# Decoder layer: attention, context-graph mixing, and capacity-limited mixture-of-experts feed-forward

A Trainium2 kernel in raw Bass, and a series of changes to it. Each change is traced through the code, then its result is given.

Each engine has its own program, and in its first phase walks the same `STEPS` list, running the stages that belong to it for four batches of 256 tokens. The PSUM areas `gen`, `proj`, `unit` and `outp` are handed over by counters: a writer claims an area after the earlier releases in `free`, and a reader waits on `full`. For routing, the tensor engine counts each token's position inside its expert, the vector engine turns the positions into slot rows, and Pool scatters token rows to `slot_dram` by indirect DMA. A second loop runs 32 expert pairs as a pipeline: transpose, gate and up, hidden, down, and a scatter to `z_dram`. The sync engine refills weights and token slots, and at the end the rows of each token are summed into `out`.

## The inputs

The reference program's inputs, by name, type and shape:

~~~text
x: float32 [4, 256, 256]
ctx_512: float32 [4, 256, 64]
L0_attn_Wqkv: float32 [768, 256]
L0_attn_Wout: float32 [256, 256]
L0_xattn_Wq: float32 [64, 64]
L0_xattn_Wk: float32 [64, 64]
L0_xattn_gamma_raw: float32 []
L0_ffn_gate_w: float32 [256, 64]
L0_ffn_bias: float32 [64]
L0_ffn_w_gate: float32 [64, 256, 96]
L0_ffn_w_up: float32 [64, 256, 96]
L0_ffn_w_down: float32 [64, 96, 256]
L0_ffn_ws_gate: float32 [256, 96]
L0_ffn_ws_up: float32 [256, 96]
L0_ffn_ws_down: float32 [96, 256]
~~~

## The kernel

This version passes the check below. Parts that the changes do not touch are left out, as marked.

~~~python
from contextlib import ExitStack
import numpy as np
import concourse.bass as bass
from concourse import mybir
F32 = mybir.dt.float32
BF16 = mybir.dt.bfloat16
I32 = mybir.dt.int32
ALU = mybir.AluOpType
ACT = mybir.ActivationFunctionType
AX = mybir.AxisListType.X
P = 128
B, S, E = 4, 256, 256
T = B * S
NT = T // P
TPB = S // P
H, D = 16, 16
DC = 64
HC = 4
TOPA = max(1, int(S * 0.3))
NE, KE, FF = 64, 6, 96
NG, KG = 8, 4
CAP = 2 * (2 * 128 * KE // NE)
CP = 64
SCALE = 2.5
NP = NE // 2
EPG = 8
PPG = EPG // 2
NSM = NE // EPG
GROUPS = ((0, 2), (2, 4), (4, 6), (6, 8))
NG2 = len(GROUPS)
RA = 8
RP = 22
ROW = 3 * E // 2
SLOTS = NE * CAP
FAR = 16384
NX = 4
NY = 8
NZ = 8
PIECES = [(t, slice(0, E)) for t in range(NT - 1)] + [(NT - 1, slice(0, E // 2)), (NT - 1, slice(E // 2, E))]
WARM = 14
EPS = 1e-5
NEG = -1e30
TERMS_Q = (0, 0, 0, 1, 1, 2)
TERMS_K = (0, 1, 2, 0, 1, 0)
KT = len(TERMS_Q) * D
HPC = P // D
STEPS = [(step[:-1] if step[0] not in "FGZ" else step[0], int(step[-1] if step[0] not in "FGZ" else step[1:])) for step in """
    A1a0 X00 A1a1 A1b0 A1c0 A2a0 X10 A1d0 A2b0 A2c0 A1b1 A1c1 A2d0 X20 A2a1 MT0 A2b1 F27 U00 U10 A2c1 A2d1 A1a2 A1d1 U20
    A1b2 F13 U30 U40 A1c2 A1d2 A2a2 U50 A2b2 F2 MS0 A1a3 ME0 MT1 F12 A2c2 U01 F8 A1b3 A2d2 U11 A1c3 A2a3 U21 F11 U31 F3
    A2b3 U41 F2 A2c3 F1 U51 MS1 ME1 F1 MT2 A2d3 F9 U02 F7 A1d3 U12 D1b0 D1a0 D1c0 F5 U22 F1 D1d0 D1e0 F1 U32 U42 F1 D20
    U52 ME2 MS2 MT3 F8 D3a0 F5 U03 F3 D1a1 F1 U13 D1b1 F1 D3b0 R0 V0 D1c1 U23 D1d1 G21 F7 G1 D1e1 U33 F4 D1a2 U43 G19
    D21 U53 MS3 P0 MT4 F10 G99 D3a1 ME3 Z6 U04 Z2 D1b2 D3b1 F9 R1 F29 Z4 D1c2 F5 G2 F1 U14 F12 D1d2 G15 U24 F16 G3 D1e2
    G17 U34 G2 F1 G99 F8 U44 P1 D22 U54 D1a3 ME4 F8 D1b3 F4 D3a2 F18 D1c3 F51 Sa0 G2 F10 Z2 D1d3 D3b2 F6 R2 G7 Z7 F8
    D1e3 G18 Z4 F22 G8 F6 P2 G6 F1 MS4 D23 Z19 D3a3 F7 G99 F1 Z6 F16 D3b3 F11 R3 Sb0 F7 Z4 Sc0 F27 Z8 F99 Z1
""".split()]
S_UNITS = [("S", 0, 0), ("S", 0, 1), ("S", 1, 0), ("S", 1, 1), ("S", 1, 2), ("S", 1, 3)]
T_UNITS = [("T", 1, 0), ("T", 0, 0), ("T", 0, 1), ("T", 1, 1), ("T", 0, 2), ("T", 0, 3)]
AREAS = {"gen": [], "proj": [], "unit": [], "out": []}
USES = {"A1b": ("gen", "xnT"), "A1d": ("gen", "v"), "D1a": ("gen", "aT"), "D1d": ("gen", "onT"), "D1e": ("gen", "att"),
        "D3a": ("gen", "x3T"), "D3b": ("gen", "lg"), "X0": ("proj", "QT"), "X1": ("proj", "KT"), "A1c": ("proj", "qk"), "D1b": ("proj", "otok"),
        "P": ("gen", "pos")}
NORMS = []
for _st, _b in STEPS:
    if _st in USES:
        AREAS[USES[_st][0]].append((USES[_st][1], _b))
    NORMS += {"A1a": [("ln1", _b)], "D1e": [("ln2", _b)], "D2": [("ln3", _b)]}.get(_st, [])
    if _st == "X2":
        AREAS["unit"] += [("sim", 0), ("sim", 1)]
    if _st == "MT" and _b >= 1:
        AREAS["gen"] += [("mT", _b - 1)]
        AREAS["out"] += [(0, _b - 1), (1, _b - 1)]
# ... lines 72 to 79 left out
def nth(area, name):
    return AREAS[area].index(name)
def decoder_kernel(nc, x, cosT, sinT, ctxT, wxT, wqkvT, woT, gamma, gate_w, bias, w_gu, w_dn, ws_gu, ws_dn, out):
    slot_dram = nc.dram_tensor("slot_rows", [SLOTS, ROW], F32, kind="Internal").ap()
    z_dram = nc.dram_tensor("expert_rows", [T * 8, E], F32, kind="Internal").ap()
    with ExitStack() as ctx:
        def sb(name, shape, dt=F32):
            return ctx.enter_context(nc.sbuf_tensor(name, shape, dt))
        def pb(name, shape):
            return ctx.enter_context(nc.psum_tensor(name, shape, F32))
        def sem(name):
            return ctx.enter_context(nc.semaphore(name))
# ... lines 92 to 121 left out
        ARENA = 31744
# ... lines 123 to 136 left out
        AT = "attention"
# ... lines 138 to 171 left out
        MO = "moe"
# ... lines 173 to 249 left out
        def filled(eng, area, name):
            eng.wait_ge(full[area], nth(area, name) + 1)
        def emptied(eng, area, name):
            n = nth(area, name)
            if area == "unit":
                eng.wait_ge(free["unit"][n % 2], n // 2 + 1)
            else:
                eng.wait_ge(free[area], n + 1)
        def unit_free(name):
            return free["unit"][nth("unit", name) % 2]
        def unit_at(name):
            return unit[:, nth("unit", name) % 2, :]
        def gate_up_weights(p):
            s = p % RP
            if s < RA:
                return ring[:, s].rearrange("p e c g f -> p e c (g f)")
            return ring2[:, s - RA, 0:8 * FF].rearrange("p (e c n) -> p e c n", e=2, c=2)
        def down_weights(p):
            s = p % RP
            return ring_dn[:, s] if s < RA else ring2[:, s - RA, 8 * FF:].rearrange("p (e n) -> p e n", e=2)
        def probs_at(key):
            return prob[:, T_UNITS.index(key), :]
        block = ctx.enter_context(nc.Block())
        @block.sync
        def _(sp):
# ... lines 275 to 288 left out
            sp.dma_start(biasb[:, :], bias.to_broadcast((P, NE))).then_inc(moe_in, 16)
            def ring_fill(p):
                sp.dma_start(gate_up_weights(p).rearrange("p e c n -> p (e c n)"), w_gu[p]).then_inc(ring_in[p % RP], 16)
                sp.dma_start(down_weights(p)[0:FF].rearrange("p e n -> p (e n)"), w_dn[p]).then_inc(ring_in[p % RP], 16)
            def stack(b, j):
                sp.wait_ge((part0, part1, part2)[j], b + 1)
                for a, dst, terms in ((0, qst, TERMS_Q), (1, kst, TERMS_K)):
                    src = parts[b % 2][:, j, 2 * a:2 * a + 2, :].rearrange("p c s -> p (c s)")
                    for n, term in enumerate(terms):
                        if term == j:
                            to = dst[b % 3][n * D:(n + 1) * D].rearrange("p (g c) s -> p g (c s)", c=2)
                            sp.dma_start(to, src).then_inc(stack_in[b], 16)
            later = {("A2d", 1): range(0, 1), ("A2d", 2): range(1, RA - 6), ("D3a", 1): range(RA - 6, RA + 5), ("D3a", 3): range(RA + 5, RP)}
            for stage, b in STEPS:
                if stage == "A2d":
# ... lines 304 to 307 left out
                    if b == B - 1:
                        sp.wait_ge(zero_ready, 1)
                        sp.dma_start(slot_dram.rearrange("(a p) w -> p a w", p=P), blank[:, :].unsqueeze(1).broadcast_to((P, SLOTS // P, ROW))).then_inc(blank_out, 16)
                        zv = z_dram.rearrange("(t p k) n -> t p k n", p=P, k=8)
                        for t in range(NT):
                            sp.dma_start(zv[t, :, 0:KE, :], zero[:, :].unsqueeze(1).broadcast_to((P, KE, E))).then_inc(z_zeroed, 16)
                if (stage, b) == ("D3a", 1):
                    filled(sp, "unit", (T_UNITS[-1], 2))
                    sp.wait_ge(adj_row, B)
                if (stage, b) == ("D3a", B - 1):
                    filled(sp, "gen", ("att", B - 1))
                for p in later.get((stage, b), ()):
                    ring_fill(p)
            def slots(g):
                if g >= NX:
                    sp.wait_ge(xt_full, PPG * (g - NX + 1))
                    sp.wait_ge(index_ready, g - NX + 1)
                for e in range(2):
                    src = slot_dram[(2 * g + e) * PPG * CAP:(2 * g + e + 1) * PPG * CAP].rearrange("(s q) w -> s (q w)", q=PPG)
                    sp.dma_start(xg[CP * e:CP * e + CAP, g % NX].rearrange("p q w -> p (q w)"), src).then_inc(slots_in[g % NX], 16)
            for k in range(KE):
                sp.wait_ge(placed[k], 16 * NT)
            for g in range(NX):
                slots(g)
            for p in range(NP):
                if p % PPG == PPG - 1 and p // PPG + NX < NSM:
                    slots(p // PPG + NX)
                if p + RP < NP:
                    sp.wait_ge(y_full, p + 1)
                    ring_fill(p + RP)
            for s in range(NY):
                sp.wait_ge(scattered[s], 16 * (NP // NY))
            zv = z_dram.rearrange("(t p k) n -> t p k n", p=P, k=8)
            ov = out.rearrange("(t p) e -> t p e", p=P)
            def rows_in(i):
                t, cols = PIECES[i]
                sp.dma_start(zin[:, i % NZ, :, cols], zv[t, :, 0:KE, cols]).then_inc(z_in[i % NZ], 16)
            for i in range(NZ):
                rows_in(i)
            for i, (t, cols) in enumerate(PIECES):
                sp.wait_ge(fin_ready, i + 1)
                sp.dma_start(ov[t, :, cols], fin[:, i % NZ, cols]).then_inc(out_done[i % NZ], 16)
                if i + NZ < len(PIECES):
                    rows_in(i + NZ)
            for s in range(NZ):
                sp.wait_ge(out_done[s], 16 * len(range(s, len(PIECES), NZ)))
        @block.tensor
        def _(pe):
            mm = nc.tensor.matmul
            def claim(area, name):
                n = nth(area, name)
                if area == "unit":
                    if n >= 2:
                        pe.wait_ge(free["unit"][n % 2], n // 2)
                elif n >= 1:
                    pe.wait_ge(free[area], n)
# ... lines 364 to 395 left out
            def project_v(b):
                claim("gen", ("v", b))
                for t in range(TPB):
                    for c in range(2):
                        last = mm(gen[:, t * E:(t + 1) * E], xnT[:, b % 2, c, t * P:(t + 1) * P], wqkv[:, c, 2 * E:3 * E], start=(c == 0), stop=(c == 1))
                last.then_inc(full["gen"], 1)
# ... lines 402 to 447 left out
            def units(n):
                def step(b):
                    if n == 0 and b >= 1:
                        emptied(pe, "gen", ("mT", b - 1))
                    if n == 0 and b < B:
                        pe.wait_ge(stack_in[b], 16 * 2 * len(TERMS_Q))
                    if b >= 1:
                        t_unit(b - 1, T_UNITS[n])
# ... lines 456 to 460 left out
            def last_outputs(b):
                if b >= 1:
                    pv(b - 1, 3)
            def adjacency_turned(b):
                claim("gen", ("aT", b))
                pe.wait_ge(adj_row, b + 1)
                for i in range(TPB):
                    for j in range(TPB):
                        last = nc.tensor.transpose(gen[:, i * S + j * P:i * S + (j + 1) * P], adj[:, TPB * b + j, i * P:(i + 1) * P], identf[:, :])
                last.then_inc(full["gen"], 1)
            def heads_by_token(b):
                claim("proj", ("otok", b))
                emptied(pe, "out", (1, b))
                for t in range(TPB):
                    for hg in range(4):
                        last = nc.tensor.transpose(proj[:, (4 * t + hg) * P:(4 * t + hg + 1) * P], oT[:, hg, t * P:(t + 1) * P], identf[:, :])
                last.then_inc(full["proj"], 1)
            def heads_by_dim(b):
                claim("gen", ("onT", b))
                emptied(pe, "proj", ("otok", b))
                for c in range(2):
                    for t in range(TPB):
                        last = nc.tensor.transpose(gen[:, (2 * c + t) * P:(2 * c + t + 1) * P], otok[:, t, c * P:(c + 1) * P], identf[:, :])
                last.then_inc(full["gen"], 1)
# ... lines 485 to 492 left out
            def transpose_x3(b):
                claim("gen", ("x3T", b))
                pe.wait_ge(x3_ready, b + 1)
                for c in range(2):
                    for t in range(TPB):
                        last = nc.tensor.transpose(gen[:, (2 * c + t) * P:(2 * c + t + 1) * P], x3[:, TPB * b + t, c * P:(c + 1) * P], identf[:, :])
                last.then_inc(full["gen"], 1)
# ... lines 500 to 508 left out
            def shared_in(n):
                claim("unit", ("sg", n))
                emptied(pe, "gen", ("x3T", 2 * n + 1))
                for g in range(2):
                    for c in range(2):
                        last = mm(unit_at(("sg", n))[0:FF, g * 512:(g + 1) * 512], wsgu[:, c, g * FF:(g + 1) * FF], x3T[:, c, n * 512:(n + 1) * 512], start=(c == 0), stop=(c == 1))
                last.then_inc(full["unit"], 1)
            def shared_out(n):
                area, to = (("unit", unit_at(("sd", 0))), ("proj", proj))[n]
                claim(area, ("sd", n))
                emptied(pe, "unit", ("sg", n))
                for j in range(4):
                    t = 4 * n + j
                    last = mm(to[:, j * E:(j + 1) * E], hsh[0:FF, t * P:(t + 1) * P], wsdn[:, :], start=True, stop=True)
                last.then_inc(full[area], 1)
            def positions(n):
                claim("gen", ("pos", n))
                pe.wait_ge(sel_ready, n + 1)
                pe.wait_ge(order_ready, 1)
                pe.wait_ge(pick_ready, 1)
                sf = selb.rearrange("p t e -> p (t e)")
                t0, t1 = GROUPS[n]
                for j in range(t1):
                    last = mm(gen[:, t0 * NE:t1 * NE], ones[:, :] if j else tri[:, :], sf[:, (NT - 1 - j + t0) * NE:(NT - 1 - j + t1) * NE], start=(j == 0), stop=(j == t1 - 1))
                last.then_inc(full["gen"], 1)
            def keep_clock(n):
                for _ in range(n):
                    mm(proj[:, 0:384], ones[:, :], ones[:, :].unsqueeze(1).broadcast_to((P, 3, P)), start=True, stop=True)
            def tokens_in(p):
                g, q = divmod(p, PPG)
                if q == 0:
                    pe.wait_ge(slots_in[g % NX], 32 * (g // NX + 1))
                if p >= 2:
                    pe.wait_ge(xt_free, p - 1)
                for c in range(2):
                    last = nc.tensor.transpose(unit[:, 0, (p % 2) * 512 + c * P:(p % 2) * 512 + (c + 1) * P], xg[:, g % NX, q, c * P:(c + 1) * P], identf[:, :])
                last.then_inc(xt_full, 1)
            def gate_up(p):
                if p == 0:
                    pe.wait_ge(moe_pads, 1)
                pe.wait_ge(xt_free, p + 1)
                pe.wait_ge(ring_in[p % RP], 32 * (p // RP + 1))
                if p >= 2:
                    pe.wait_ge(hid_ready, p - 1)
                for c in range(2):
                    for e in range(2):
                        last = mm(unit[CP * e:CP * e + CP, 1, (p % 2) * 512:(p % 2) * 512 + 2 * FF], xgT[:, p % 2, c, CP * e:CP * (e + 1)],
                                  gate_up_weights(p)[:, e, c], start=(c == 0), stop=(c == 1), tile_position=(0, CP * e))
                last.then_inc(gu_full, 1)
            def hidden(p):
                pe.wait_ge(hid_ready, p + 1)
                if p >= 1:
                    pe.wait_ge(ht_free, p)
                nc.tensor.transpose(outp[0:FF, 0:P], hid[:, p % 2, :], identf[:, :]).then_inc(ht_full, 1)
            def down(p):
                pe.wait_ge(ht_free, p + 1)
                if p >= 2:
                    pe.wait_ge(y_free, p - 1)
                for e in range(2):
                    last = mm(proj[CP * e:CP * e + CP, (p % 2) * 512:(p % 2) * 512 + E], hidT[0:FF, p % 2, CP * e:CP * (e + 1)],
                              down_weights(p)[0:FF, e, :], start=True, stop=True, tile_position=(0, CP * e))
                last.then_inc(y_full, 1)
            run = {"X0": lambda b: context_projection(0), "X1": lambda b: context_projection(1), "X2": lambda b: similarity(),
                   "A1b": transpose_norm, "A1c": project_qk, "A1d": project_v, "MT": shifts_turned, "ME": last_outputs,
                   "D1a": adjacency_turned, "D1b": heads_by_token, "D1d": heads_by_dim, "D1e": project_out,
                   "D3a": transpose_x3, "D3b": router, "Sa": shared_in, "Sc": shared_out, "P": positions, **{f"U{n}": units(n) for n in range(6)}}
            for stage, b in STEPS:
                if stage in run:
                    run[stage](b)
            positions(NG2 - 1)
            if ("Sc", 0) not in STEPS:
                shared_out(0)
            shared_in(1)
            emptied(pe, "unit", ("sd", 0))
            emptied(pe, "unit", ("sg", 1))
            pe.wait_ge(placed[KE - 3], 16 * NT)
            keep_clock(WARM)
            for p in range(NP + 3):
                if p < NP:
                    tokens_in(p)
                if 0 <= p - 1 < NP:
                    gate_up(p - 1)
                if 0 <= p - 3 < NP:
                    down(p - 3)
                if 0 <= p - 2 < NP:
                    hidden(p - 2)
            pe.wait_ge(y_free, NP)
            shared_out(1)
        @block.scalar
        def _(sc):
            steps = [0]
            act_fn = nc.scalar.activation
            def link(ins):
                steps[0] += 1
                ins.then_inc(act_step, 1)
                sc.wait_ge(act_step, steps[0])
            def copy_ctx(name, dst):
                filled(sc, "proj", (name, 0))
                nc.scalar.copy(dst, proj[:, :]).then_inc(free["proj"], 1)
            def similarity():
                sc.wait_ge(gamma_in, 16)
                act_fn(gam[:, 1:2], gam[:, 0:1], ACT.Sigmoid).then_inc(gamma_sig, 1)
                for u in range(2):
                    filled(sc, "unit", ("sim", u))
                    nc.scalar.copy(simS[:, 4 * u:4 * u + 4, :].rearrange("p t s -> p (t s)"), unit[:, u, :]).then_inc(sim_ready, 1)
                    act_fn(adj[:, 4 * u:4 * u + 4, :].rearrange("p t s -> p (t s)"), unit[:, u, :], ACT.Sigmoid,
                           scale=1.0 / (HC * (DC // HC) ** 0.5)).then_inc(free["unit"][u], 1)
            def spread(dst, src, kind, b):
                k = int(kind[2]) - 1
                sc.wait_ge(norm_ready, NORMS.index((kind, b)) + 1)
                for t in range(TPB):
                    ins = act_fn(dst[:, t, :], src[:, t, :], ACT.Identity, bias=shift[:, k, t:t + 1], scale=rstd[:, k, t:t + 1])
                return ins
            def rows_of(b):
                return res[:, TPB * b:TPB * b + TPB, :]
            def norm1(b):
                if b >= 2:
                    filled(sc, "gen", ("xnT", b - 2))
                spread(xn[:, b % 2], rows_of(b), "ln1", b).then_inc(xn_ready, 1)
            def mixing(b):
                if b == 0:
                    sc.wait_ge(gamma_ready, 1)
                sc.wait_ge(norm_ready, NORMS.index(("ln2", b)) + 1)
                for t in range(TPB):
                    ins = act_fn(mix[:, t, :], adj[:, TPB * b + t, :], ACT.Identity, bias=shift[:, 1, t:t + 1], scale=gam[:, 3:4])
                ins.then_inc(spread_ready, 1)
            def moe_input(b):
                spread(x3[:, TPB * b:TPB * b + TPB, :], rows_of(b), "ln3", b).then_inc(x3_ready, 1)
            def norm_dims(b):
                filled(sc, "gen", ("xnT", b))
                nc.scalar.copy(xnT[:, b % 2].rearrange("p c s -> p (c s)"), gen[:, :]).then_inc(free["gen"], 1)
# ... lines 640 to 646 left out
            def first_part(b):
                sc.wait_ge(roped, b + 1)
                if b >= 2:
                    sc.wait_ge(stack_in[b - 2], 16 * 2 * len(TERMS_Q))
                nc.scalar.copy(parts[b % 2][:, 0], qkc).then_inc(part0, 1)
            def second_part(b):
                sc.wait_ge(rest_ready, b + 1)
                nc.scalar.copy(parts[b % 2][:, 1], qkc).then_inc(part1, 1)
            def head_outputs(b, half):
                filled(sc, "out", (half, b))
                if b >= 1:
                    filled(sc, "proj", ("otok", b - 1))
                nc.scalar.copy(oT[:, 2 * half:2 * half + 2, :].rearrange("p g s -> p (g s)"), outp[:, :]).then_inc(free["out"], 1)
# ... lines 660 to 674 left out
            def last_outputs(m):
                if m >= 1:
                    head_outputs(m - 1, 1)
            def output_dims(b):
                filled(sc, "gen", ("onT", b))
                nc.scalar.copy(onT.rearrange("p c s -> p (c s)"), gen[:, :]).then_inc(free["gen"], 1)
            def x3_dims(b):
                moe_input(b)
                filled(sc, "gen", ("x3T", b))
                nc.scalar.copy(x3T[:, :, b * S:(b + 1) * S], gen[:, :].rearrange("p (c s) -> p c s", c=2)).then_inc(free["gen"], 1)
            def logits(b):
                filled(sc, "gen", ("lg", b))
                nc.scalar.copy(logit[:, TPB * b:TPB * b + TPB, :], gen[:, 0:TPB * NE].rearrange("p (t e) -> p t e", t=TPB)).then_inc(free["gen"], 1)
# ... lines 688 to 694 left out
            def shared_silu(n):
                filled(sc, "unit", ("sg", n))
                act_fn(ssh[0:FF, n * 512:(n + 1) * 512], unit_at(("sg", n))[0:FF, 0:512], ACT.Silu).then_inc(sh_act, 1)
# ... lines 698 to 704 left out
            for p in range(NP + 3):
# ... lines 706 to 711 left out
                if 0 <= p - 3 < NP:
                    q = p - 3
                    sc.wait_ge(y_full, q + 1)
                    if q >= NY:
                        sc.wait_ge(scattered[q % NY], 16 * (q // NY))
                    sc.wait_ge(index_ready, q // PPG + 1)
                    act_fn(yrow[:, q % NY, :], proj[:, (q % 2) * 512:(q % 2) * 512 + E], ACT.Copy, scale=wslot[:, q:q + 1]).then_inc(y_free, 1)
        @block.gpsimd
        def _(gp):
            steps = [0]
            def link(ins):
                steps[0] += 1
                ins.then_inc(pool_step, 1)
                gp.wait_ge(pool_step, steps[0])
            pool = nc.gpsimd
            link(pool.memset(cexp[:, 0:1], -0.5))
            link(pool.memset(identf[:, :], 0.0))
            pool.affine_select(out=identf[:, :], in_=identf[:, :], compare_op=ALU.not_equal, fill=1.0,
                               base=0, pattern=[[-1, P]], channel_multiplier=1).then_inc(ident_ready, 1)
            gp.wait_ge(ident_ready, 1)
            def inverse_root(kind, b):
                n = NORMS.index((kind, b))
                k = int(kind[2]) - 1
                gp.wait_ge(var_ready, n + 1)
                if b >= 1:
                    gp.wait_ge({"ln1": xn_ready, "ln2": spread_ready, "ln3": x3_ready}[kind], b)
                pool.tensor_scalar(nmean[:, :], mv[:, k, :, 0], -1.0, None, ALU.mult)
                link(pool.tensor_scalar(srs[:, :], mv[:, k, :, 1], EPS, None, ALU.add))
                link(pool.tensor_tensor(rstd[:, k, :], srs[:, :], cexp[:, 0:1].broadcast_to((P, TPB)), ALU.pow))
                if kind == "ln2":
                    link(pool.tensor_scalar(rstd[:, k, :], rstd[:, k, :], gam[:, 2:3], None, ALU.mult))
                    link(pool.tensor_scalar(grow[:, :], rstd[:, k, :], 1.0, None, ALU.add))
                pool.tensor_tensor(shift[:, k, :], nmean[:, :], rstd[:, k, :], ALU.mult).then_inc(norm_ready, 1)
                gp.wait_ge(norm_ready, n + 1)
            def constants():
                link(pool.memset(vaug.rearrange("p a t h d -> p (a t h d)"), 0.0))
                pool.memset(vaug[:, :, :, :, D:D + 1].rearrange("p a t h o -> p (a t h) o"), 1.0).then_inc(vaug_ready, 1)
                gp.wait_ge(vaug_ready, 1)
                link(pool.tensor_copy(identb[:, :], identf[:, :]))
                link(pool.memset(masks, 0.0))
# ... lines 752 to 764 left out
            def gamma_constants():
                gp.wait_ge(gamma_sig, 1)
                link(pool.tensor_scalar(gam[:, 2:3], gam[:, 1:2], -1.0, 1.0, ALU.mult, ALU.add))
                pool.tensor_scalar(gam[:, 3:4], gam[:, 1:2], 0.5, None, ALU.mult).then_inc(gamma_ready, 1)
                gp.wait_ge(gamma_ready, 1)
                link(pool.memset(blank[:, :], 0.0))
                pool.memset(blank[:, E:ROW].rearrange("p (e v) -> p e v", v=2)[:, :, 1], float(FAR)).then_inc(zero_ready, 1)
            def moe_constants():
                link(pool.memset(tri[:, :], 1.0))
                link(pool.affine_select(out=tri[:, :], in_=tri[:, :], compare_op=ALU.is_ge, fill=0.0, base=-1,
                                        pattern=[[1, P]], channel_multiplier=-1))
                link(pool.memset(ones[:, :], 1.0))
                link(pool.iota(ebase[:, :].rearrange("p (g q e) -> p g q e", q=PPG, e=2), pattern=[[-EPG * CAP, NSM], [-1, PPG], [-PPG * CAP, 2]], base=FAR, channel_multiplier=0, allow_small_or_imprecise_dtypes=True))
                link(pool.iota(tok8[:, :], pattern=[[8 * P, NT]], base=-1, channel_multiplier=8, allow_small_or_imprecise_dtypes=True))
                link(pool.memset(keep[:, :, :], 1.0))
                pool.memset(keep[:, :, 0:1], 0.0).then_inc(order_ready, 1)
                gp.wait_ge(order_ready, 1)
            def times_sin(b):
                if b == 0:
                    return
                gp.wait_ge(shuffled, b)
                pool.tensor_tensor(qks, qks, sinb.unsqueeze(1).broadcast_to((P, 4, S)), ALU.mult).then_inc(sin_done, 1)
            def rope_sum(b):
                if b >= 1:
                    gp.wait_ge(sin_done, b + 1)
                    emptied(gp, "proj", ("qk", b))
                    pool.tensor_tensor(qkc, qkc, qks, ALU.add).then_inc(roped, 1)
            def first_rest(b):
                if b >= 1:
                    gp.wait_ge(part0, b + 1)
                    pool.tensor_tensor(qkc, qkc, parts[b % 2][:, 0], ALU.subtract).then_inc(rest_ready, 1)
            def third_part(b):
                if b >= 1:
                    gp.wait_ge(part1, b + 1)
                    pool.tensor_tensor(parts[b % 2][:, 2], qkc, parts[b % 2][:, 1], ALU.subtract).then_inc(part2, 1)
                if b == 1:
                    gamma_constants()
                if b == 2:
                    moe_constants()
            def routing_constants(_):
                filled(gp, "gen", ("v", B - 1))
                gp.wait_ge(stack_in[B - 1], 16 * 2 * len(TERMS_Q))
                filled(gp, "unit", (T_UNITS[-1], 1))
                link(pool.memset(gsum, NEG))
                link(pool.memset(gpick, NEG))
                link(pool.memset(epick, 3 * NEG))
                link(pool.memset(cand[:, :, NE:], 3 * NEG))
                pool.memset(selb[:, 0:NT - 1, :], 0.0).then_inc(pick_ready, 1)
            last_slot = gp.to_reg(SLOTS - 1)
            last_row = gp.to_reg(T * 8 - 1)
            placements = [(t, k) for t in range(NT) for k in range(KE)]
            def place_rows(n):
                if n and len(placements) == NT * KE:
                    gp.wait_ge(blank_out, 16)
                for _ in range(min(n, len(placements))):
                    t, k = placements.pop(0)
                    gp.wait_ge(place_ready, [t0 <= t < t1 for t0, t1 in GROUPS].index(True) + 1)
                    pool.indirect_dma_start(out=slot_dram, out_offset=bass.IndirectOffsetOnAxis(ap=place[:, t, k:k + 1], axis=0),
                                            in_=rows[:, t, :], in_offset=None, bounds_check=last_slot,
                                            oob_is_err=False).then_inc(placed[k], 16)
            run = {"V": routing_constants, "Z": lambda n: place_rows(min(n, len(placements) - TPB * KE)), "A1a": lambda b: inverse_root("ln1", b), "A2a": times_sin, "A2b": rope_sum, "A2c": first_rest, "A2d": third_part,
                   "D1e": lambda b: inverse_root("ln2", b), "D2": lambda b: inverse_root("ln3", b)}
            for stage, b in STEPS:
                if (stage, b) == ("A1b", 0):
                    constants()
                if stage in run:
                    run[stage](b)
            place_rows(NT * KE - TPB * KE - (NT * KE - len(placements)))
            gp.wait_ge(x3_ready, B)
            filled(gp, "gen", ("att", B - 1))
            link(pool.memset(xgT, 0.0))
            link(pool.memset(rowi, FAR))
            pool.memset(wslot, 0.0).then_inc(moe_pads, 1)
            place_rows(TPB * KE)
            def scatter(p):
                gp.wait_ge(y_free, p + 1)
                pool.indirect_dma_start(out=z_dram, out_offset=bass.IndirectOffsetOnAxis(ap=rowi[:, p:p + 1], axis=0),
                                        in_=yrow[:, p % NY, :], in_offset=None, bounds_check=last_row,
                                        oob_is_err=False).then_inc(scattered[p % NY], 16)
            gp.wait_ge(z_zeroed, 16 * NT)
            for p in range(NP):
                scatter(p)
        @block.vector
        def _(ve):
            steps = [0]
            v = nc.vector
            def mark(ins):
                steps[0] += 1
                ins.then_inc(dve_step, 1)
                return steps[0]
            def need(n):
                ve.wait_ge(dve_step, n)
            def link(ins):
                need(mark(ins))
# ... lines 859 to 889 left out
            def fill(n):
                for _ in range(n):
                    at_tile[0] = max(at_tile[0], next(filler))
            def stats(kind, b, src):
                k = int(kind[2]) - 1
                if NORMS.index((kind, b)):
# ... lines 896 to 905 left out
            def pads():
                v.memset(ctxs[DC:P, :], 0.0)
                v.memset(wx[DC:P, :, :], 0.0)
                v.memset(wx[0:DC, :, DC:P], 0.0).then_inc(pads_ready, 1)
            def rows_of(b):
                return res[:, TPB * b:TPB * b + TPB, :]
            def adj_of(b):
                return adj[:, TPB * b:TPB * b + TPB, :]
            def norm1_stats(b):
                ve.wait_ge(x_in[b], 16)
                stats("ln1", b, rows_of(b))
            def rope_products(b):
# ... lines 918 to 925 left out
                else:
                    ins.then_inc(shuffled, 1)
                v.tensor_tensor(qkc, pv, cosb.unsqueeze(1).broadcast_to((P, 4, S)), ALU.mult).then_inc(free["proj"], 1)
                if b == 0:
                    need(done)
                    v.tensor_tensor(qks, qks, sinb.unsqueeze(1).broadcast_to((P, 4, S)), ALU.mult).then_inc(sin_done, 1)
            def rope_sum(b):
                if b >= 1:
                    return
                ve.wait_ge(sin_done, b + 1)
                emptied(ve, "proj", ("qk", b))
                v.tensor_tensor(qkc, qkc, qks, ALU.add).then_inc(roped, 1)
            def first_rest(b):
                if b == 0:
                    ve.wait_ge(part0, 1)
                    v.tensor_tensor(qkc, qkc, parts[0][:, 0], ALU.subtract).then_inc(rest_ready, 1)
            def third_part(b):
                if b == 0:
                    ve.wait_ge(part1, 1)
                    v.tensor_tensor(parts[0][:, 2], qkc, parts[0][:, 1], ALU.subtract).then_inc(part2, 1)
            def shifts_turned(b):
                if b >= 1:
                    filled(ve, "gen", ("mT", b - 1))
                    if b >= 2:
                        filled(ve, "unit", (T_UNITS[-1], b - 2))
                    v.tensor_copy(nmT, genb[:, 0:S]).then_inc(free["gen"], 1)
            def maxima(i):
                def step(b):
# ... lines 954 to 960 left out
                    v.tensor_reduce(nmax[:, t, c * u:c * u + c], unit_at((key, b)).rearrange("p (h k) -> p h k", k=n), axis=AX,
                                    op=ALU.max, negate=True).then_inc(unit_free((key, b)), 1)
                return step
            def shift_parts(b):
# ... lines 965 to 972 left out
                link(v.tensor_copy(nmp[:, :, H:2 * H], nmr))
                v.tensor_tensor(nmp[:, :, 2 * H:3 * H], nmr, nmp[:, :, H:2 * H], ALU.subtract).then_inc(shift_ready, 1)
            def add_transposed(b):
                filled(ve, "gen", ("aT", b))
                v.tensor_tensor(adj_of(b), adj_of(b), gen[:, :].rearrange("p (t e) -> p t e", t=TPB), ALU.add).then_inc(free["gen"], 1)
            def head_average(b):
                filled(ve, "proj", ("otok", b))
# ... lines 980 to 983 left out
                v.tensor_tensor(otok.rearrange("p t (h d) -> p t h d", d=D), ov[:, :, :, 0:D],
                                rec.unsqueeze(3).broadcast_to((P, TPB, H, D)), ALU.mult).then_inc(free["proj"], 1)
            def attention_residual(b):
                filled(ve, "gen", ("att", b))
                v.tensor_tensor(rows_of(b), rows_of(b), gen[:, :].rearrange("p (t e) -> p t e", t=TPB), ALU.add).then_inc(free["gen"], 1)
                emptied(ve, "gen", ("att", b))
                stats("ln2", b, rows_of(b))
# ... lines 991 to 998 left out
            def routing(n):
# ... lines 1000 to 1003 left out
                if n == 0:
                    ve.wait_ge(stack_in[B - 1], 16 * 2 * len(TERMS_Q))
                    filled(ve, "gen", ("v", B - 1))
                    ve.wait_ge(pick_ready, 1)
# ... lines 1008 to 1065 left out
                chosen = selb[:, NT - 1 + t0:NT - 1 + t1, :]
                v.tensor_scalar(chosen, eout[:, ts, 0:NE], -NEG / 10, None, ALU.is_ge).then_inc(sel_ready, 1)
                yield
                fl = lambda a: a.rearrange("p t e -> p (t e)")
                ve.wait_ge(sel_ready, n + 1)
                done = mark(v.tensor_tensor(wsel[:, ts], score[:, ts], chosen, ALU.mult))
                yield
                need(done)
                done = mark(v.reduce_sum(wsum[:, ts], wsel[:, ts], axis=AX))
                yield
                need(done)
                done = mark(v.reciprocal(wsum[:, ts], wsum[:, ts]))
                yield
                need(done)
                v.scalar_tensor_tensor(meta[:, ts, :, 0], wsel[:, ts], SCALE, wsum[:, ts].unsqueeze(2).broadcast_to((P, nt, NE)), ALU.mult, ALU.mult)
                yield
                filled(ve, "gen", ("pos", n))
                taken = gen[:, t0 * NE:t1 * NE].rearrange("p (t e) -> p t e", t=nt)
                held = mark(v.scalar_tensor_tensor(kept[:, ts], taken, float(CAP), chosen, ALU.is_lt, ALU.mult))
                yield
                aim = mark(v.scalar_tensor_tensor(goal[:, ts], taken, -float(PPG), ebase[:, :].unsqueeze(1).broadcast_to((P, nt, NE)), ALU.mult, ALU.add))
                yield
                need(aim)
                done = mark(v.tensor_tensor(goal[:, ts], goal[:, ts], kept[:, ts], ALU.mult))
                yield
                v.tensor_tensor_scan(fl(rank[:, ts]), fl(keep[:, 0:nt, :]), fl(kept[:, ts]), 0.0, ALU.mult, ALU.add).then_inc(free["gen"], 1)
                yield
                need(done)
                for t in range(t0, t1):
                    done = mark(v.max(top8[:, t, :], goal[:, t, :]))
                    yield
                emptied(ve, "gen", ("pos", n))
                v.tensor_tensor(meta[:, ts, :, 1], rank[:, ts], tok8[:, ts].unsqueeze(2).broadcast_to((P, nt, NE)), ALU.add)
                yield
                need(done)
                v.tensor_scalar(place[:, ts], top8[:, ts], -1.0, float(FAR), ALU.mult, ALU.add).then_inc(place_ready, 1)
                yield
            routers = [routing(n) for n in range(NG2)]
            router_at = [0]
            def route_next(n):
                router_at[0] = n
            def route_some(n):
                for _ in range(n):
                    next(routers[router_at[0]], None)
            def shared_hidden(n):
                ve.wait_ge(sh_act, n + 1)
                cols = slice(n * 512, (n + 1) * 512)
                v.tensor_tensor(hsh[0:FF, cols], ssh[0:FF, cols], unit_at(("sg", n))[0:FF, 512:1024], ALU.mult).then_inc(unit_free(("sg", n)), 1)
            def shared_add(n):
                area, of = (("unit", unit_at(("sd", 0))), ("proj", proj[:, :]))[n]
                filled(ve, area, ("sd", n))
                r = res[:, 4 * n:4 * n + 4, :].rearrange("p t e -> p (t e)")
                v.tensor_tensor(r, r, of, ALU.add).then_inc(free["proj"] if n else unit_free(("sd", 0)), 1)
            def slot_meta(g):
                ve.wait_ge(slots_in[g % NX], 32 * (g // NX + 1))
                if g == 0:
                    ve.wait_ge(moe_pads, 1)
# ... lines 1123 to 1147 left out
            for p in range(NP + 3):
                if p < NP:
# ... lines 1150 to 1154 left out
                    v.tensor_copy(xgT[:, p % 2].rearrange("p c (e s) -> p (c e) s", e=2)[:, :, 0:CAP],
                                  unit[:, 0, (p % 2) * 512:(p % 2) * 512 + E].rearrange("p (a s) -> p a s", a=4)[:, :, 0:CAP]).then_inc(xt_free, 1)
                if 0 <= p - 1 < NP:
                    q = p - 1
                    ve.wait_ge(act_ready, q + 1)
                    if q >= 2:
                        ve.wait_ge(ht_full, q - 1)
                    v.tensor_tensor(hid[:, q % 2, :], act[:, q % 2, :], unit[:, 1, (q % 2) * 512 + FF:(q % 2) * 512 + 2 * FF], ALU.mult).then_inc(hid_ready, 1)
                if 0 <= p - 2 < NP:
                    q = p - 2
                    ve.wait_ge(ht_full, q + 1)
                    if q >= 2:
                        ve.wait_ge(y_full, q - 1)
                    v.tensor_copy(hidT[0:FF, q % 2, :], outp[0:FF, 0:P]).then_inc(ht_free, 1)
                if p % PPG == 1 and p // PPG < NSM:
                    slot_meta(p // PPG)
            shared_add(1)
            for i, (t, cols) in enumerate(PIECES):
# ... lines 1173 to 1180 left out
                need(rest)
                v.tensor_tensor(fin[:, i % NZ, cols], z[:, 0, cols], z[:, 2, cols], ALU.add).then_inc(fin_ready, 1)
def rope_tables():
    inv = 1.0 / np.float32(10000.0) ** (np.arange(0, D, 2, dtype=np.float32) / np.float32(D))
    ang = np.outer(np.arange(S, dtype=np.float32), inv.astype(np.float32)).astype(np.float32)
    ang = np.concatenate([ang, ang], axis=-1).T
    sign = np.where(np.arange(D) % 2 == 0, -1.0, 1.0).astype(np.float32)[:, None]
    cos, sin = np.cos(ang).astype(np.float32), (np.sin(ang) * sign).astype(np.float32)
    return np.repeat(cos, HPC, axis=0), np.repeat(sin, HPC, axis=0)
def kernel(x, ctx_512, L0_attn_Wqkv, L0_attn_Wout, L0_xattn_Wq, L0_xattn_Wk, L0_xattn_gamma_raw, L0_ffn_gate_w, L0_ffn_bias,
# ... lines 1191 to 1216 left out
    for name, arr in ins.items():
        arr = _np.ascontiguousarray(arr)
        arrays[f"in_{name}"] = arr
        args.append(nc.dram_tensor(f"in_{name}", arr.shape, _mybir.dt.from_np(arr.dtype), kind="ExternalInput").ap())
    args.append(nc.dram_tensor("out_0", (T, E), _mybir.dt.float32, kind="ExternalOutput").ap())
# ... lines 1222 to 1225 left out
~~~

## The check

Each version is built for the chip and then run in the instruction-level simulator with its race detector on. The run must end, and the outputs must be finite and agree with the reference within bounds. A version can fail by a data race (a PSUM bank conflict among them), a semaphore race, a deadlock, NaN or inf, wrong values, a read of memory that it has not written, or a refusal by the build. The simulator fills memory that was never written with NaN and refuses most reads of bytes that still belong to an earlier tile.

## Change 1, to the kernel above

~~~diff
--- before.py
+++ after.py
@@ -579,9 +579,11 @@
             if ("Sc", 0) not in STEPS:
                 shared_out(0)
             shared_in(1)
+            positions(NG2 - 1)
             emptied(pe, "unit", ("sd", 0))
             emptied(pe, "unit", ("sg", 1))
-            pe.wait_ge(placed[KE - 3], 16 * NT)
+            for k in range(KE):
+                pe.wait_ge(placed[k], 16 * NT)
             keep_clock(WARM)
             for p in range(NP + 3):
                 if p < NP:
~~~

The change adds a call of `positions(NG2 - 1)` after `shared_in(1)`, keeping the earlier one, and makes the tensor engine wait on every `placed[k]`, not only `placed[KE - 3]`, before `keep_clock(WARM)`. Two things are to be checked: whether each write of `gen` by `positions(NG2 - 1)` is ordered against the vector engine's reads of it, and whether every `placed[k]` reaches `16 * NT` without later tensor-engine work.

`NG2 - 1` is 3, and `positions(3)` writes `gen[:, 384:512]` with eight matmuls. Its `claim("gen", ("pos", 3))` waits for `free["gen"]` to reach that entry's index, and both calls look up the same entry. After the first call's increment of `full["gen"]` the vector engine reads those columns for `kept` and `goal`; the entry's own release comes only with the later `tensor_tensor_scan`. The second call's waits on `claim`, `sel_ready`, `order_ready` and `pick_ready` were all met for the first call. Between the calls, `shared_in(1)` waits on `unit` and `("x3T", 3)`, not on that release. Nothing keeps the second set of matmuls out of the bank while `kept` is computed. The Trainium skill's page "PSUM — Partial Sum Buffer" says two engines on one bank and quadrant are not arbitrated.

`place_rows` issues 48 placements, eight per `placed[k]`, so each reaches 128, which is `16 * NT`. The last twelve need `place_ready` at 4, fed by the first call. That wait can be met; the unordered write of `gen` is the fault.

Verdict: it fails with a data race.

Result: the version failed with a data race.

~~~text
PsumBankConflict: PSUM bank conflict (core 0): DVE READ(gen) and the earlier PE WRITE(gen) both use PSUM bank 6, partitions 0-31, and nothing orders them: the earlier instruction is PE instruction #1004 and engine DVE is only synchronized with PE instructions through #992. Two engines may not access one 2048-byte PSUM bank within the same 32-partition quadrant at the same time, reads included and whether or not their bytes overlap (here partitions 0-127 on PE and 0-127 on DVE): the bank is one single-ported RAM per partition and the hardware does not arbitrate. On trn2 the NEFF runs to completion and NRT reports TRAINIUM_NC_ERROR_TYPE_PSUM_COLLISION (NRT_EXEC_COMPLETED_WITH_ERR, code 1004), a colliding read can return corrupted data and a colliding Activation or DVE write is mostly dropped; measured for every pairing of a PE write, an Activation read or write and a DVE read or write in one block, clean across quadrants and across banks. Order the two with a semaphore wait, or put them on different banks. (neuron-cc's scheduler fences such pairs, in a pass concourse does not run; Tile serializes the accesses to each PSUM bank.)
[cut]
~~~

## Change 2, to the kernel above

This one passes the check and is taken as given; a later change starts from it.

~~~diff
--- before.py
+++ after.py
@@ -26,7 +26,7 @@
 EPG = 8
 PPG = EPG // 2
 NSM = NE // EPG
-GROUPS = ((0, 2), (2, 4), (4, 6), (6, 8))
+GROUPS = ((0, 4), (4, 6), (6, 8))
 NG2 = len(GROUPS)
 RA = 8
 RP = 22
@@ -45,13 +45,7 @@
 KT = len(TERMS_Q) * D
 HPC = P // D
 STEPS = [(step[:-1] if step[0] not in "FGZ" else step[0], int(step[-1] if step[0] not in "FGZ" else step[1:])) for step in """
-    A1a0 X00 A1a1 A1b0 A1c0 A2a0 X10 A1d0 A2b0 A2c0 A1b1 A1c1 A2d0 X20 A2a1 MT0 A2b1 F27 U00 U10 A2c1 A2d1 A1a2 A1d1 U20
-    A1b2 F13 U30 U40 A1c2 A1d2 A2a2 U50 A2b2 F2 MS0 A1a3 ME0 MT1 F12 A2c2 U01 F8 A1b3 A2d2 U11 A1c3 A2a3 U21 F11 U31 F3
-    A2b3 U41 F2 A2c3 F1 U51 MS1 ME1 F1 MT2 A2d3 F9 U02 F7 A1d3 U12 D1b0 D1a0 D1c0 F5 U22 F1 D1d0 D1e0 F1 U32 U42 F1 D20
-    U52 ME2 MS2 MT3 F8 D3a0 F5 U03 F3 D1a1 F1 U13 D1b1 F1 D3b0 R0 V0 D1c1 U23 D1d1 G21 F7 G1 D1e1 U33 F4 D1a2 U43 G19
-    D21 U53 MS3 P0 MT4 F10 G99 D3a1 ME3 Z6 U04 Z2 D1b2 D3b1 F9 R1 F29 Z4 D1c2 F5 G2 F1 U14 F12 D1d2 G15 U24 F16 G3 D1e2
-    G17 U34 G2 F1 G99 F8 U44 P1 D22 U54 D1a3 ME4 F8 D1b3 F4 D3a2 F18 D1c3 F51 Sa0 G2 F10 Z2 D1d3 D3b2 F6 R2 G7 Z7 F8
-    D1e3 G18 Z4 F22 G8 F6 P2 G6 F1 MS4 D23 Z19 D3a3 F7 G99 F1 Z6 F16 D3b3 F11 R3 Sb0 F7 Z4 Sc0 F27 Z8 F99 Z1
+    A1a0 X00 A1b0 A1c0 A2a0 X10 A1d0 A2b0 A2c0 A1a1 A1b1 A1c1 A2d0 A2a1 F26 X20 MT0 U00 U10 A2b1 A2c1 A2d1 A1a2 U20 F13 A1d1 A1b2 U30 A1c2 A1d2 A2a2 U40 U50 A2b2 A1a3 MS0 F2 A2c2 MT1 F12 ME0 F1 U01 F11 A1b3 A2d2 U11 A1c3 A2a3 U21 F1 F10 F1 U31 F1 A2b3 F2 U41 F3 U51 A2c3 MS1 F2 ME1 MT2 F3 A2d3 F5 U02 F10 A1d3 U12 D1b0 D1a0 D1c0 F5 U22 D1d0 D1e0 F1 U32 F1 F3 U42 D20 F1 U52 ME2 MS2 F1 MT3 F9 D3a0 U03 F5 D1a1 F1 U13 D1b1 D3b0 D1c1 F7 U23 D1d1 D1e1 U33 F4 D1a2 U43 D21 U53 F1 MS3 F1 MT4 F8 D3a1 ME3 F1 F9 U04 D3b1 D1b2 D1c2 R0 F7 F29 U14 U24 D1d2 V0 G15 G8 D1e2 G1 F3 G13 D22 U34 F2 F1 P0 U44 G99 U54 ME4 D1a3 F10 D1b3 D1c3 Z1 D3a2 F16 Z2 F8 F3 F46 Z7 Sa0 F3 D1d3 F1 D3b2 G10 Z2 R1 F7 D1e3 F17 F2 Z8 F1 G21 Z6 MS4 F1 G1 D23 Z5 P1 Z9 D3a3 F6 F1 F4 D3b3 Z2 Sb0 G4 G99 F8 F8 F2 R2 Z8 F4 Sc0 F9 F99 Z5
 """.split()]
 S_UNITS = [("S", 0, 0), ("S", 0, 1), ("S", 1, 0), ("S", 1, 1), ("S", 1, 2), ("S", 1, 3)]
 T_UNITS = [("T", 1, 0), ("T", 0, 0), ("T", 0, 1), ("T", 1, 1), ("T", 0, 2), ("T", 0, 3)]
@@ -323,8 +317,8 @@
                     sp.wait_ge(xt_full, PPG * (g - NX + 1))
                     sp.wait_ge(index_ready, g - NX + 1)
                 for e in range(2):
-                    src = slot_dram[(2 * g + e) * PPG * CAP:(2 * g + e + 1) * PPG * CAP].rearrange("(s q) w -> s (q w)", q=PPG)
-                    sp.dma_start(xg[CP * e:CP * e + CAP, g % NX].rearrange("p q w -> p (q w)"), src).then_inc(slots_in[g % NX], 16)
+                    src = slot_dram[g * EPG * CAP:(g + 1) * EPG * CAP].rearrange("(q e s) w -> e s q w", e=2, s=CAP)[e]
+                    sp.dma_start(xg[CP * e:CP * e + CAP, g % NX], src).then_inc(slots_in[g % NX], 16)
             for k in range(KE):
                 sp.wait_ge(placed[k], 16 * NT)
             for g in range(NX):
@@ -575,13 +569,14 @@
             for stage, b in STEPS:
                 if stage in run:
                     run[stage](b)
-            positions(NG2 - 1)
             if ("Sc", 0) not in STEPS:
                 shared_out(0)
             shared_in(1)
+            positions(NG2 - 1)
             emptied(pe, "unit", ("sd", 0))
             emptied(pe, "unit", ("sg", 1))
-            pe.wait_ge(placed[KE - 3], 16 * NT)
+            for k in range(KE):
+                pe.wait_ge(placed[k], 16 * NT)
             keep_clock(WARM)
             for p in range(NP + 3):
                 if p < NP:
@@ -774,7 +769,7 @@
                 link(pool.affine_select(out=tri[:, :], in_=tri[:, :], compare_op=ALU.is_ge, fill=0.0, base=-1,
                                         pattern=[[1, P]], channel_multiplier=-1))
                 link(pool.memset(ones[:, :], 1.0))
-                link(pool.iota(ebase[:, :].rearrange("p (g q e) -> p g q e", q=PPG, e=2), pattern=[[-EPG * CAP, NSM], [-1, PPG], [-PPG * CAP, 2]], base=FAR, channel_multiplier=0, allow_small_or_imprecise_dtypes=True))
+                link(pool.iota(ebase[:, :], pattern=[[-CAP, NE]], base=FAR, channel_multiplier=0, allow_small_or_imprecise_dtypes=True))
                 link(pool.iota(tok8[:, :], pattern=[[8 * P, NT]], base=-1, channel_multiplier=8, allow_small_or_imprecise_dtypes=True))
                 link(pool.memset(keep[:, :, :], 1.0))
                 pool.memset(keep[:, :, 0:1], 0.0).then_inc(order_ready, 1)
@@ -820,9 +815,9 @@
                     t, k = placements.pop(0)
                     gp.wait_ge(place_ready, [t0 <= t < t1 for t0, t1 in GROUPS].index(True) + 1)
                     pool.indirect_dma_start(out=slot_dram, out_offset=bass.IndirectOffsetOnAxis(ap=place[:, t, k:k + 1], axis=0),
-                                            in_=rows[:, t, :], in_offset=None, bounds_check=last_slot,
+                                            in_=rows[:, t, :], in_offset=None, bounds_check=SLOTS - 1,
                                             oob_is_err=False).then_inc(placed[k], 16)
-            run = {"V": routing_constants, "Z": lambda n: place_rows(min(n, len(placements) - TPB * KE)), "A1a": lambda b: inverse_root("ln1", b), "A2a": times_sin, "A2b": rope_sum, "A2c": first_rest, "A2d": third_part,
+            run = {"V": routing_constants, "Z": place_rows, "A1a": lambda b: inverse_root("ln1", b), "A2a": times_sin, "A2b": rope_sum, "A2c": first_rest, "A2d": third_part,
                    "D1e": lambda b: inverse_root("ln2", b), "D2": lambda b: inverse_root("ln3", b)}
             for stage, b in STEPS:
                 if (stage, b) == ("A1b", 0):
@@ -839,7 +834,7 @@
             def scatter(p):
                 gp.wait_ge(y_free, p + 1)
                 pool.indirect_dma_start(out=z_dram, out_offset=bass.IndirectOffsetOnAxis(ap=rowi[:, p:p + 1], axis=0),
-                                        in_=yrow[:, p % NY, :], in_offset=None, bounds_check=last_row,
+                                        in_=yrow[:, p % NY, :], in_offset=None, bounds_check=T * 8 - 1,
                                         oob_is_err=False).then_inc(scattered[p % NY], 16)
             gp.wait_ge(z_zeroed, 16 * NT)
             for p in range(NP):
@@ -1083,7 +1078,7 @@
                 taken = gen[:, t0 * NE:t1 * NE].rearrange("p (t e) -> p t e", t=nt)
                 held = mark(v.scalar_tensor_tensor(kept[:, ts], taken, float(CAP), chosen, ALU.is_lt, ALU.mult))
                 yield
-                aim = mark(v.scalar_tensor_tensor(goal[:, ts], taken, -float(PPG), ebase[:, :].unsqueeze(1).broadcast_to((P, nt, NE)), ALU.mult, ALU.add))
+                aim = mark(v.tensor_tensor(goal[:, ts], ebase[:, :].unsqueeze(1).broadcast_to((P, nt, NE)), taken, ALU.subtract))
                 yield
                 need(aim)
                 done = mark(v.tensor_tensor(goal[:, ts], goal[:, ts], kept[:, ts], ALU.mult))
~~~

## Change 3, on top of change 2

This one passes the check and is taken as given; later changes start from it.

~~~diff
--- before.py
+++ after.py
@@ -805,8 +805,6 @@
                 link(pool.memset(epick, 3 * NEG))
                 link(pool.memset(cand[:, :, NE:], 3 * NEG))
                 pool.memset(selb[:, 0:NT - 1, :], 0.0).then_inc(pick_ready, 1)
-            last_slot = gp.to_reg(SLOTS - 1)
-            last_row = gp.to_reg(T * 8 - 1)
             placements = [(t, k) for t in range(NT) for k in range(KE)]
             def place_rows(n):
                 if n and len(placements) == NT * KE:
~~~

## Change 4, on top of change 3

~~~diff
--- before.py
+++ after.py
@@ -569,6 +569,7 @@
             for stage, b in STEPS:
                 if stage in run:
                     run[stage](b)
+            positions(NG2 - 1)
             if ("Sc", 0) not in STEPS:
                 shared_out(0)
             shared_in(1)
~~~

The change adds a call of `positions(NG2 - 1)` right after the `STEPS` loop of the tensor engine, while the call after `shared_in(1)` stays. Two things are to be checked: whether `sel_ready` reaches `NG2` without work that the tensor engine issues after the added call, and whether the `claim` in each call keeps its matmuls off `gen` while the vector engine reads the last group's positions.

`sel_ready` gains one increment per group, from the `tensor_scalar` that writes `chosen`, and `positions(2)` waits for 3. Group 2 covers tiles 6 and 7, which are batch 3. The tensor engine's part in their logits is `transpose_x3(3)` and `router(3)`, run at `D3a3` and `D3b3` inside the loop, so those inputs are issued before the added call.

Each call runs `claim("gen", ("pos", 2))`, which waits for `free["gen"]` to reach one and the same index. The first call's eight matmuls fill `gen[:, 384:512]` and raise `full["gen"]`; the vector engine then reads those columns for `kept`. The release of this entry comes later, at `tensor_tensor_scan`. `Sc0` is in `STEPS`, so only `shared_in(1)` separates the calls, and it waits on `unit` and `("x3T", 3)`. The second call finds every wait already met and rewrites the columns, starting over with `start=(j == 0)`, with nothing ordering it after the read. By the Trainium skill's page "PSUM — Partial Sum Buffer", a matmul write and a vector read in one bank and quadrant collide. The claim does not protect `gen`.

Verdict: it fails with a data race.

Result: the version failed with a data race.

~~~text
PsumBankConflict: PSUM bank conflict (core 0): DVE READ(gen) and the earlier PE WRITE(gen) both use PSUM bank 6, partitions 0-31, and nothing orders them: the earlier instruction is PE instruction #1002 and engine DVE is only synchronized with PE instructions through #990. Two engines may not access one 2048-byte PSUM bank within the same 32-partition quadrant at the same time, reads included and whether or not their bytes overlap (here partitions 0-127 on PE and 0-127 on DVE): the bank is one single-ported RAM per partition and the hardware does not arbitrate. On trn2 the NEFF runs to completion and NRT reports TRAINIUM_NC_ERROR_TYPE_PSUM_COLLISION (NRT_EXEC_COMPLETED_WITH_ERR, code 1004), a colliding read can return corrupted data and a colliding Activation or DVE write is mostly dropped; measured for every pairing of a PE write, an Activation read or write and a DVE read or write in one block, clean across quadrants and across banks. Order the two with a semaphore wait, or put them on different banks. (neuron-cc's scheduler fences such pairs, in a pass concourse does not run; Tile serializes the accesses to each PSUM bank.)
[cut]
~~~

## Change 5, on top of change 3

~~~diff
--- before.py
+++ after.py
@@ -45,7 +45,13 @@
 KT = len(TERMS_Q) * D
 HPC = P // D
 STEPS = [(step[:-1] if step[0] not in "FGZ" else step[0], int(step[-1] if step[0] not in "FGZ" else step[1:])) for step in """
-    A1a0 X00 A1b0 A1c0 A2a0 X10 A1d0 A2b0 A2c0 A1a1 A1b1 A1c1 A2d0 A2a1 F26 X20 MT0 U00 U10 A2b1 A2c1 A2d1 A1a2 U20 F13 A1d1 A1b2 U30 A1c2 A1d2 A2a2 U40 U50 A2b2 A1a3 MS0 F2 A2c2 MT1 F12 ME0 F1 U01 F11 A1b3 A2d2 U11 A1c3 A2a3 U21 F1 F10 F1 U31 F1 A2b3 F2 U41 F3 U51 A2c3 MS1 F2 ME1 MT2 F3 A2d3 F5 U02 F10 A1d3 U12 D1b0 D1a0 D1c0 F5 U22 D1d0 D1e0 F1 U32 F1 F3 U42 D20 F1 U52 ME2 MS2 F1 MT3 F9 D3a0 U03 F5 D1a1 F1 U13 D1b1 D3b0 D1c1 F7 U23 D1d1 D1e1 U33 F4 D1a2 U43 D21 U53 F1 MS3 F1 MT4 F8 D3a1 ME3 F1 F9 U04 D3b1 D1b2 D1c2 R0 F7 F29 U14 U24 D1d2 V0 G15 G8 D1e2 G1 F3 G13 D22 U34 F2 F1 P0 U44 G99 U54 ME4 D1a3 F10 D1b3 D1c3 Z1 D3a2 F16 Z2 F8 F3 F46 Z7 Sa0 F3 D1d3 F1 D3b2 G10 Z2 R1 F7 D1e3 F17 F2 Z8 F1 G21 Z6 MS4 F1 G1 D23 Z5 P1 Z9 D3a3 F6 F1 F4 D3b3 Z2 Sb0 G4 G99 F8 F8 F2 R2 Z8 F4 Sc0 F9 F99 Z5
+    A1a0 X00 A1b0 A1c0 A2a0 X10 A1d0 A1a1 A2b0 A1b1 A1c1 A2c0 A2d0 A2a1 X20 F4
+    MT0 A2b1 F31 U00 U10 F7 A2c1 A2d1 A1a2 A1d1 U20 A1b2 F18 U30 A1c2 A1d2 A2a2 F6 U40 F3 U50 A2b2 A1a3 MS0 A2c2 A2d2
+    MT1 A1b3 ME0 F13 U01 F11 U11 A1c3 A2a3 U21 A2b3 F12 A2c3 U31 A2d3 F2 U41 U51 MS1 F1
+    MT2 ME1 U02 F6 A1d3 U12 D1b0 D1a0 D1c0 U22 D1d0 F5 D1e0 U32 D20 U42 U52 ME2 D3a0 MS2
+    MT3 F8 U03 D1a1 U13 D1b1 D3b0 D1c1 U23 D1d1 U33 D1e1 U43 D1a2 D21 U53 MS3
+    MT4 D3a1 ME3 F21 U04 D1b2 U14 D3b1 R0 D1c2 U24 V0 D1d2 G24 F30 U34 D1e2 G13 P0 G99 U44 U54 ME4 F14 D22 Z6 D1a3 F4 D1b3 D3a2 D1c3 Z6 D3b2 R1
+    F11 D1d3 F18 Z6 Sa0 F53 G19 D1e3 Z6 G10 P1 G99 D23 Z4 D3a3 MS4 F99 Z8 Sb0 D3b3 R2 Sc0
 """.split()]
 S_UNITS = [("S", 0, 0), ("S", 0, 1), ("S", 1, 0), ("S", 1, 1), ("S", 1, 2), ("S", 1, 3)]
 T_UNITS = [("T", 1, 0), ("T", 0, 0), ("T", 0, 1), ("T", 1, 1), ("T", 0, 2), ("T", 0, 3)]
@@ -323,12 +329,11 @@
                 sp.wait_ge(placed[k], 16 * NT)
             for g in range(NX):
                 slots(g)
-            for p in range(NP):
-                if p % PPG == PPG - 1 and p // PPG + NX < NSM:
-                    slots(p // PPG + NX)
-                if p + RP < NP:
-                    sp.wait_ge(y_full, p + 1)
-                    ring_fill(p + RP)
+            for p in range(RP, NP):
+                sp.wait_ge(y_full, p - RP + 1)
+                ring_fill(p)
+                if p % PPG == 0 and p // PPG < NSM:
+                    slots(p // PPG)
             for s in range(NY):
                 sp.wait_ge(scattered[s], 16 * (NP // NY))
             zv = z_dram.rearrange("(t p k) n -> t p k n", p=P, k=8)
@@ -535,7 +540,10 @@
                 if p >= 2:
                     pe.wait_ge(xt_free, p - 1)
                 for c in range(2):
-                    last = nc.tensor.transpose(unit[:, 0, (p % 2) * 512 + c * P:(p % 2) * 512 + (c + 1) * P], xg[:, g % NX, q, c * P:(c + 1) * P], identf[:, :])
+                    for e in range(2):
+                        at0 = (p % 2) * 512 + c * P + CP * e
+                        own = slice(CP * e, CP * e + CAP)
+                        last = nc.tensor.transpose(unit[:, 0, at0:at0 + CAP], xg[own, g % NX, q, c * P:(c + 1) * P], identf[own, own])
                 last.then_inc(xt_full, 1)
             def gate_up(p):
                 if p == 0:
~~~

The change replaces `STEPS`, rewrites the sync engine's refill loop around `ring_fill` and `slots`, and splits each transpose in `tokens_in` into two of `CAP` rows. Two things are to be checked: whether the `unit` columns copied into `xgT` are all written by the narrower transposes, and whether `slots` runs for every group that `tokens_in` and `slot_meta` await on `slots_in`.

The vector copy into `xgT` views 256 columns of `unit` as four blocks of 64 and reads the first 48 of each. The transposes start at offsets 0, 64, 128 and 192 and are 48 wide, so every copied column is written. Their inputs, however, start at SBUF partitions 0 and 64, which are different row tiles of the array. Both write all 128 partitions within the same 512 fp32 columns, one 2 KiB bank, back to back with no wait. The Trainium skill's page "PSUM — Partial Sum Buffer" says different row tiles may not access one bank at the same time and that software must synchronize them. The first two transposes of `tokens_in(0)` already collide.

`slots` runs for groups 0 to 3, then in the loop over p from 22 to 31 only at 24 and 28, for groups 6 and 7. Groups 4 and 5 are never loaded. `tokens_in(16)` needs `slots_in[0]` at 64, and group 0 supplies 32, so it would stall there. That second fault lies at pair 16; the collision at pair 0 is met first.

Verdict: it fails with a data race.

Result: the version failed with a data race.

~~~text
PsumBankConflict: PSUM bank conflict (core 0): PE WRITE(unit) and the earlier PE WRITE(unit) both use PSUM bank 0, partitions 0-31, and nothing orders them: the earlier instruction is PE instruction #1009 and engine PE is only synchronized with PE instructions through #994. PSUM collision: two Tensor Engine matmuls from different row tiles (stationary operands at SBUF partitions 0 and 64, tiling mode 64x128) write the same PSUM bank quadrant (partitions 0-127 and 0-127) without ordering. The PE array runs different row tiles of one tiling mode concurrently; on trn2 this is NRT error 1004 (PSUM_COLLISION) at 4 or more fp32 columns per matmul and silently wrong sums at 1-2 columns. Order the two with a semaphore wait, or put them on different banks. (neuron-cc's scheduler fences such pairs, in a pass concourse does not run; Tile serializes the accesses to each PSUM bank.)
[cut]
~~~
